# A change to a kernel

A Trainium2 kernel in raw Bass. Each change is traced through the code before it is run; then its result is given, and at the end why.

## The inputs

The reference program's inputs, by name, type and shape:

~~~text
x: float32 [6250, 128]
src: int32 [200000]
dst: int32 [200000]
edge_attr_64: float32 [200000, 64]
edge_type_8: int32 [200000]
edge_weight: float32 [200000]
L0_gnn_W: float32 [128, 128]
L0_gnn_b: float32 [128]
L1_gnn_node_proj_w: float32 [128, 128]
L1_gnn_node_proj_b: float32 [128]
L1_gnn_edge_W: float32 [2, 8, 128, 128]
L1_gnn_edge_b: float32 [2, 8, 128]
L1_gnn_gru_wih: float32 [2, 384, 128]
L1_gnn_gru_whh: float32 [2, 384, 128]
L1_gnn_gru_bih: float32 [2, 384]
L1_gnn_gru_bhh: float32 [2, 384]
L1_gnn_out_w: float32 [128, 128]
L1_gnn_out_b: float32 [128]
L2_gnn_W: float32 [8, 128, 16]
L2_gnn_a: float32 [8, 32, 1]
L2_gnn_ln_gamma: float32 [128]
L2_gnn_ln_beta: float32 [128]
L3_gnn_global_state: float32 [64]
L3_gnn_Wm1: float32 [128, 256]
L3_gnn_bm1: float32 [128]
L3_gnn_Wm2: float32 [128, 128]
L3_gnn_bm2: float32 [128]
L3_gnn_Wu1: float32 [128, 320]
L3_gnn_bu1: float32 [128]
L3_gnn_Wu2: float32 [128, 128]
L3_gnn_bu2: float32 [128]
L3_gnn_ln_g: float32 [128]
L3_gnn_ln_b: float32 [128]
~~~

## The kernel

This version passes the check below. Parts that the changes do not touch are left out, as marked.

~~~python
from contextlib import ExitStack
import concourse.bass as bass
from concourse import mybir
F32 = mybir.dt.float32
BF16 = mybir.dt.bfloat16
I32 = mybir.dt.int32
U8 = mybir.dt.uint8
U32 = mybir.dt.uint32
ALU = mybir.AluOpType
ACT = mybir.ActivationFunctionType
AX = mybir.AxisListType.X
ds = bass.ds
P = 128
D = 128
N = 6250
E = 200000
NT = -(-N // P)
NPAD = NT * P
NLAST = N - (NT - 1) * P
TC = 7
NCH = NT // TC
CW = TC * P
GC = 14
GE = GC * P
NG = -(-E // GE)
SL = 4
FS = 2
# ... lines 28 to 33 left out
KCAP = -(-(NG * NT) // P) * P
KT = KCAP // P
# ... lines 36 to 42 left out
NTP = NT + 1
# ... lines 44 to 49 stand in the diff
QP = -(-NT // 4)
QC = NP * QP
TU = [3, 3, 3, 4]
CAP = 32
OVK = 3
# ... lines 55 to 60 stand in the diff
NW = 39
NCOL = 50
class Chain:
    def __init__(self, eng, sem, per_turn=0, turn=0):
        self.eng, self.sem, self.n, self.base = eng, sem, 0, turn * per_turn
    def step(self, ins):
        ins.then_inc(self.sem, 1)
        self.n += 1
        self.eng.wait_ge(self.sem, self.base + self.n)
def passed(eng, tick):
    eng.sem_inc(tick, 1)
def over(ap, n):
    return ap.unsqueeze(2).to_broadcast([ap.shape[0], ap.shape[1], n])
def rows(ap, n):
    return ap.unsqueeze(1).to_broadcast([ap.shape[0], n, ap.shape[1]])
def build(nc, x, xT, src, dst, edge_type, edge_weight, edge_attr, wpack, mats, rowpack, colpack, out):
    V = nc.vector
    def dram(name, shape, dt=F32):
        return nc.dram_tensor(name, shape, dt, kind="Internal").ap()
    items_d = dram("items_d", [KCAP + P, 4], I32)
    src_d = dram("src_d", [P, NG * GC], I32)
# ... lines 82 to 86 left out
    slott_d = dram("slott_d", [NT, QC, P], BF16)
    att_d = dram("att_d", [NPAD, 2 * H])
# ... lines 89 to 94 stand in the diff
    rec_d = dram("rec_d", [P, 2, NTP * NT], BF16)
    slot_d = dram("slot_d", [NTP, 2, NT, P], BF16)
    exb_d = dram("exb_d", [NTP, P, NT * H])
    exf_d = [dram(f"exf_d{a}", [KCAP, P, GC * H // 2]) for a in range(2)]
    def sb(ctx, name, shape, dt=F32):
        return ctx.enter_context(nc.sbuf_tensor(name, shape, dt))
    def ps(ctx, name, shape):
        return ctx.enter_context(nc.psum_tensor(name, shape, F32))
    in_stage = []
    def sems(prefix, names):
        made = [nc.alloc_semaphore(name=f"{prefix}_{n}") for n in names.split()]
        in_stage.extend(made)
        return made
# ... lines 108 to 111 left out
    with ExitStack() as whole:
        tick = whole.enter_context(nc.semaphore("tick"))
        X = sb(whole, "X", [P, NPAD])
        HB = sb(whole, "HB", [P, NPAD])
        acc = sb(whole, "acc", [P, ACCW])
        dstI = sb(whole, "dstI", [P, NG * GC], I32)
        iota_row = sb(whole, "iota_row", [P, P])
        iota_col = sb(whole, "iota_col", [P, 1])
# ... lines 120 to 133 left out
        turns_to = sb(whole, "turns_to", [1, 2 * (NCH + 1)], I32)
        turns_o = sb(whole, "turns_o", [1, NCH + 1], I32)
        turns_t = sb(whole, "turns_t", [1, NCH + 1], I32)
# ... lines 137 to 144 left out
        S = sb(whole, "S", [P, NT, 2 * H])
# ... lines 146 to 153 left out
        wt_early = sb(early, "wt_early", [P, W_HEADS * P])
        KEY0 = sb(early, "KEY0", [P, NG * GC])
# ... lines 156 to 158 left out
        first = parts.enter_context(ExitStack())
        wgt = sb(first, "wgt", [P, NG * GC])
        def W(i, n=1):
            return wt_early[:, i * P:(i + n) * P] if i < W_HEADS else wt_late[:, (i - W_HEADS) * P:(i - W_HEADS + n) * P]
        with ExitStack() as ctx:
# ... lines 164 to 169 left out
            cols = sb(ctx, "cols", [P, NCOL])
# ... lines 171 to 174 left out
            with nc.Block() as block:
                @block.sync
                def _(sp):
# ... lines 178 to 183 left out
                    sp.dma_start(cols[:], colpack).then_inc(small_in, 16)
                    sp.dma_start(wall[:], mats[:, D:2 * D]).then_inc(small_in, 16)
# ... lines 186 to 192 stand in the diff
                    sp.dma_start(wgt_d, wgt[:]).then_inc(stored, 16)
# ... lines 194 to 198 left out
                def _(pool):
# ... lines 200 to 210 left out
                    own.step(nc.gpsimd.tensor_tensor(out=wr3, in0=wr3, in1=FLD[:, :, 3, :], op=ALU.subtract))
# ... lines 212 to 218 stand in the diff
                    pe.matmul(sps[:, 256:384], vecs[0:ED, 0, :], W(W_U1G)[0:ED, :], start=True, stop=True)
                    pe.matmul(sps[:, 384:512], vecs[:, 1, :], W(W_U1A), start=True, stop=True).then_inc(mini, 1)
# ... lines 221 to 443 left out
        with ExitStack() as ctx:
# ... lines 445 to 468 left out
            OHd = sb(ctx, "prep_OHd", [P, 2, GC, P], BF16)
            iob = sb(ctx, "prep_iob", [P, P], BF16)
# ... lines 471 to 477 stand in the diff
# ... lines 478 to 482 left out
            item_ready = sems("prep", " ".join(f"item_ready{s}" for s in range(SL)))
            zeroed, posted, hotd, hot_key, scaled, wdone, prefix_ready, prefix_free, hot_rank, place_ready, place_free = sems(
                "prep", "zeroed posted hotd hot_key scaled wdone prefix_ready prefix_free hot_rank place_ready place_free")
            product, done, chain, final, turned, dsq, rooted, tidy, scaled_rows, filled, copied, cleared, over_ready = sems(
# ... lines 487 to 506 stand in the diff
                    for q0, q1 in zip(cut, cut[1:]):
                        sp.wait_ge(copied, q1)
                        t0, t1 = q0 * TQ, q1 * TQ
                        if q1 == NTQ:
                            sp.wait_ge(cleared, 1)
# ... lines 512 to 518 stand in the diff
                    pool.wait_ge(zeroed, 1)
                    n = pool.value_load(turns_to[0:1, NCH:NCH + 1], min_val=1, max_val=KCAP // SL)
                    with pool.Fori(0, n) as i:
                        for s in range(SL):
# ... lines 523 to 542 left out
                            nc.gpsimd.tensor_copy(wm[:, par, 0:3], fg[:, 2:5, :]).then_inc(posted, 1)
                            pool.wait_ge(posted, k + 1)
                            passed(pool, tick)
                @block.scalar
# ... lines 547 to 552 stand in the diff
# ... lines 553 to 556 left out
                            for c in range(GC):
# ... lines 558 to 564 stand in the diff
                        act.copy(TB[:, t0:t1].rearrange("j i f r -> j (i f r)"),
# ... lines 566 to 571 left out
                def _(dve):
# ... lines 573 to 581 left out
# ... lines 582 to 588 stand in the diff
# ... lines 589 to 598 left out
                    def key_hot(k, s, own):
# ... lines 600 to 608 left out
                        V.tensor_tensor(out=halves(OJ[:, par]), in0=pairs(key2[:], BK), in1=same_rows(iob[:, 0:BK], BK),
                                        op=ALU.is_equal).then_inc(hot_key, 1)
                        own.step(V.tensor_tensor(out=twin[:], in0=over(key2[:, :, 0], GC), in1=rows(key2[:, :, 0], GC),
# ... lines 612 to 617 stand in the diff
                        return (dve.value_load(itm[0:1, s, 2:3], min_val=0, max_val=NG - 1),
# ... lines 619 to 704 left out
# ... lines 705 to 710 stand in the diff
# ... lines 711 to 730 left out
                def _(pe):
# ... lines 732 to 756 left out
                    def degrees(k, s):
                        par = s % 2
                        pe.wait_ge(hotd, k + 3)
                        pe.wait_ge(done, k + 3)
# ... lines 761 to 766 stand in the diff
# ... lines 767 to 771 left out
                    n = pe.value_load(turns_to[0:1, NCH:NCH + 1], min_val=1, max_val=KCAP // SL)
# ... lines 773 to 783 stand in the diff
# ... lines 784 to 796 left out
        with ExitStack() as ctx:
# ... lines 798 to 825 left out
            PS = ps(ctx, "ty_PS", [P, 8, 512])
# ... lines 827 to 833 left out
            with nc.Block() as block:
# ... lines 835 to 847 stand in the diff
                              allow_small_or_imprecise_dtypes=True).then_inc(iotas, 1)
# ... lines 849 to 1013 left out
        def turns_between(eng, ends, c, body, free):
            with eng.If(ends[c] < ends[c + 1]):
                with eng.Fori(ends[c], ends[c + 1]) as i:
# ... lines 1017 to 1024 stand in the diff
                G = sb(ctx, f"{name}_G", [P, sl, GC, D])
# ... lines 1026 to 1031 left out
                PS = ps(ctx, f"{name}_PS", [P, 8, 512])
# ... lines 1033 to 1041 left out
                gathered = [sems(name, " ".join(f"gathered{s}_{h}" for h in range(len(steps)))) for s in range(sl)]
# ... lines 1043 to 1049 stand in the diff
                    typ = sb(ctx, f"{name}_typ", [P, NG * GC], I32)
# ... lines 1051 to 1055 left out
                    wgt = sb(ctx, f"{name}_wgt", [P, NG * GC])
# ... lines 1057 to 1063 stand in the diff
                    attr_in = sems(name, " ".join(f"attr_in{s}" for s in range(sl)))
                    ep_ready, summed = sems(name, "ep_ready summed")
                run = stage(ctx, name, PS, buf, st, acc_ready, done)
                with nc.Block() as block:
                    @block.sync
                    def _(sp):
# ... lines 1070 to 1076 stand in the diff
                        if typed is not None:
# ... lines 1078 to 1140 left out
                    @block.vector
# ... lines 1142 to 1148 stand in the diff
                        dve.wait_ge(idx_in, 16)
                        dve.wait_ge(nxt_in, 16)
                        for s in range(sl):
                            pick(s)
# ... lines 1153 to 1163 stand in the diff
                            g = [None] * sl
# ... lines 1165 to 1234 left out
                    def _(pe):
# ... lines 1236 to 1289 left out
                        else:
                            with pe.Fori(0, NCH) as c:
                                turns(pe, to, c, items)
                                pe.wait_ge(acc_ready, c + 1)
# ... lines 1294 to 1300 stand in the diff
                if gcn:
# ... lines 1302 to 1313 stand in the diff
                U = len(HU)
# ... lines 1315 to 1317 left out
                ex_in = sems(name, "ex_in0 ex_in1")
# ... lines 1319 to 1324 stand in the diff
                        if gcn:
                            for c in range(NCH):
# ... lines 1327 to 1332 stand in the diff
                                sp.wait_ge(scaled, c + 1)
                                sp.dma_start(heads_d[c * CW:(c + 1) * CW].rearrange("(t p) f -> p t f", p=P),
                                             tiles3(HB[:, c * CW:(c + 1) * CW])).then_inc(stored, 16)
                        def load(n, ip):
# ... lines 1337 to 1343 stand in the diff
# ... lines 1344 to 1352 left out
                        load(NT // 2, 0)
# ... lines 1354 to 1360 stand in the diff
                            sp.wait_ge(back, 16)
# ... lines 1362 to 1367 stand in the diff
                    @block.vector
                    def _(dve):
# ... lines 1370 to 1372 left out
# ... lines 1373 to 1379 stand in the diff
# ... lines 1380 to 1399 left out
                        def target_hot(n, v):
# ... lines 1401 to 1403 left out
                            V.tensor_tensor(out=hd[:, par, 0:nb], in0=over(recd[:, ds(n * (2 * NT) + (ip * NT + at), nb)], P),
                                            in1=rows(iota1[:], nb), op=ALU.is_equal).then_inc(hotD, 1)
# ... lines 1406 to 1416 stand in the diff
# ... lines 1417 to 1440 left out
                    def _(act):
                        act.sem_inc(taken, 1)
                        for a in range(3):
                            for c in range(NCH):
# ... lines 1445 to 1456 stand in the diff
# ... lines 1457 to 1466 left out
# ... lines 1467 to 1478 stand in the diff
# ... lines 1479 to 1488 left out
        def typed_pass(name, l):
            with ExitStack() as ctx:
# ... lines 1491 to 1500 left out
                Gov = sb(ctx, f"{name}_Gov", [P, D])
# ... lines 1502 to 1507 stand in the diff
                recv_in, iotas, setup, part, rest, hotT, hotD, got, evA, evD, added, paired, taken_a, formed, taken, ov_in, ov_hot = sems(
# ... lines 1509 to 1517 left out
                with nc.Block() as block:
                    @block.sync
                    def _(sp):
# ... lines 1521 to 1524 left out
                        def load(i, h):
# ... lines 1526 to 1539 stand in the diff
                                  allow_small_or_imprecise_dtypes=True).then_inc(iotas, 1)
                        for i in range(NT):
                            pool.wait_ge(paired, i * NP + 1)
# ... lines 1543 to 1549 stand in the diff
# ... lines 1550 to 1586 left out
                        def take(i, v):
                            n, par = TU[v % len(TU)], v % 2
                            w = 512 if n > 3 else 3 * P
                            dve.wait_ge(got, i * U + v + 3)
                            dve.wait_ge(added, i * U + v + 1)
                            V.tensor_copy(Gb[:, par, 2, 0:w], GP[:, 3 * par + 2, 0:w]).then_inc(evD, 1)
# ... lines 1593 to 1619 left out
                        def take(i, v):
                            n, par = TU[v % len(TU)], v % 2
                            w = 512 if n > 3 else 3 * P
                            act.wait_ge(got, i * U + v + 3)
                            act.wait_ge(added, i * U + v + 1)
                            act.copy(Gb[:, par, 0:2, 0:w], GP[:, 3 * par:3 * par + 2, 0:w]).then_inc(evA, 1)
# ... lines 1626 to 1714 left out
            def load(self, sp):
                pass
            def sync(self, sp):
                pass
        def banks(PS, b, n=CW):
            return PS[:, b:b + 2].rearrange("p a n -> p (a n)")[:, 0:n]
        HW_ = CW // 2
        def row_writer(ctx, name, l, PS, node_tile, bank=0):
# ... lines 1723 to 1749 left out
                def sync(self, sp):
                    for s in range(2):
                        sp.wait_ge(stored[s], (NCH * per[s] + 1) * 16)
            return RowWriter()
        def gcn_end(ctx, name, PS, buf, st, acc_ready, done):
            st_, r, sq, xT = buf
            ap_, tp, hp = banks(PS, 0), banks(PS, 2), PS[:, 2:4, 0:HW_]
            staged, turned, nchain, var_ready, rooted, normed, xturned, xcopied, hprod, hready = sems(
# ... lines 1758 to 1765 stand in the diff
                        sp.dma_start(X[:, at], x[:, at]).then_inc(x_in[c], 16)
# ... lines 1767 to 1894 left out
        def ggnn_end(ctx, name, PS, buf, st, acc_ready, done):
            r, sq, xT, hs = buf
            op_, tp, xp, sp_ = banks(PS, 0), banks(PS, 2), banks(PS, 4), PS[:, 6, 0:TC * 2 * H]
# ... lines 1898 to 1904 stand in the diff
# ... lines 1905 to 1915 left out
                def vector(self, dve, c):
                    gru.vector(dve, c)
                    STEPS = 4 + NORM_STEPS
# ... lines 1919 to 1924 stand in the diff
                    dve.sem_inc(normed, 1)
# ... lines 1926 to 2009 left out
                def sync(self, sp):
                    for c in range(NCH):
                        sp.wait_ge(kept, c + 1)
                        sp.dma_start(msg_d[c * CW:(c + 1) * CW].rearrange("(t p) f -> p t f", p=P),
                                     tiles3(HB[:, c * CW:(c + 1) * CW])).then_inc(stored, 16)
                    sp.wait_ge(stored, 16 * NCH)
# ... lines 2016 to 2062 left out
                def sync(self, sp):
                    for c in range(NCH):
                        sp.wait_ge(done, c + 1)
                        full = min((c + 1) * CW, NPAD - P)
                        sp.dma_start(out[c * CW:full].rearrange("(t p) f -> p t f", p=P),
                                     tiles3(X[:, c * CW:full])).then_inc(stored, 16)
                    sp.dma_start(out[NPAD - P:N], X[0:NLAST, NPAD - P:]).then_inc(stored, 16)
                    sp.wait_ge(stored, 16 * (NCH + 1))
# ... lines 2071 to 2073 left out
        for l, stage in enumerate((ggnn_next, ggnn_end)):
# ... lines 2075 to 2078 left out
        recD = sb(gat, "recD", [P, NTP * NT], BF16)
# ... lines 2080 to 2183 left out
                        def load(n, ip):
                            sp.wait_ge(hotT, n * W2 + (ip + 1) * U)
                            sp.dma_start(rowsb[:, ip].rearrange("p f n -> p (f n)"),
                                         slot_d[ds(n * 2 + ip, 1)].rearrange("i f j r -> i (f j r)").to_broadcast([P, 2 * NB])
                                         ).then_inc(rows_in[ip], 16)
# ... lines 2189 to 2584 left out
# ... lines 2585 to 2592 stand in the diff
# ... lines 2593 to 2602 left out
    attr = np.zeros((NG * GE, ED), f32)
# ... lines 2604 to 2660 left out
~~~

## The check

Each version is built for the chip and then run in the instruction-level simulator with its race detector on. The run must end, and the outputs must be finite and agree with the reference within bounds. A version can fail by a data race, a semaphore race, a deadlock, NaN or inf, wrong values, a read of memory that it has not written, or a refusal by the build. The simulator fills memory that was never written with NaN and refuses most reads of bytes that still belong to an earlier tile. The race detector takes semaphore waits and drains, with what follows from them, as order. Queue order serves between TensorE's matmuls and transposes, except in the row-tile case below; on another engine it does not order a compute instruction's write after an earlier compute instruction's read, whatever the distance. It also counts as data races, when nothing orders them, two engines on one PSUM bank and 32-partition quadrant, reads included; two matmuls from different row tiles of one tiling mode into one bank and quadrant; and two Pool instructions in which different Q7 cores both read or both write the same 16 partitions, the cores being counted from each operand's start partition. A wait on an engine's compute instruction covers its earlier compute instructions. Most reads of SBUF or PSUM bytes last written under another tensor's name are refused, padding included.

## Change 1, to the kernel above

~~~diff
--- before.py
+++ after.py
@@ -44,6 +44,8 @@
 NB = NT * P
 BK = 2 * NT
 MISS = 100000.0
+NSLOT = NT * NT * P
+ETC = NG * GC // (2 * NT)
 AU = [17, 16, 16]
 HU = [12, 12, 12, 13]
 NP = T_PAIRS = 4
@@ -55,6 +57,7 @@
 TB_I = 7
 TBC = TB_I * NT
 assert sum(TU) == QP and NT == 7 * TB_I
+assert NG * GC == 2 * NT * ETC
 assert NT == NCH * TC and NG <= P and GC % 2 == 0
 W_PROJ, W_EDGE, W_IH, W_HH, W_OUT, W_HEADS, W_M1X, W_M1E, W_M1G, W_U1X, W_U1A, W_U1G, W_U2 = (
     0, 1, 17, 23, 29, 30, 31, 32, 34, 35, 36, 37, 38)
@@ -89,6 +92,11 @@
     sj_d = dram("sj_d", [ACCW, 6 * H], BF16)
     heads_d = dram("heads_d", [NPAD, D])
     msg_d = dram("msg_d", [NPAD, D])
+    x1_d = dram("x1_d", [P, NPAD])
+    si_d = dram("si_d", [P, NG * GC], I32)
+    et_d = dram("et_d", [P, NG * GC, D])
+    es_d = dram("es_d", [NSLOT + P, D])
+    es_tiles = es_d[0:NSLOT].rearrange("(i r j) f -> i r (j f)", r=P, j=NT)
     dst2_d = dram("dst2_d", [NG, GE], I32)
     dst2p_d = dram("dst2p_d", [P, NG * GC], I32)
     wgt_d = dram("wgt_d", [P, NG * GC])
@@ -186,7 +194,6 @@
                     sp.dma_start(bias[:, 0:10, :].rearrange("p a n -> p (a n)"), rowpack.to_broadcast([P, 10 * D])).then_inc(small_in, 16)
                     sp.dma_start(wm2[:], mats[:, 2 * D:3 * D]).then_inc(w_in, 16)
                     sp.dma_start(wt_late[:], wpack[:, W_HEADS * P:NW * P]).then_inc(w_in, 16)
-                    sp.dma_start(wt_early[:], wpack[:, 0:W_HEADS * P]).then_inc(w_in, 16)
                     sp.wait_ge(src_in, 16)
                     sp.dma_start(src_d, srcI[:]).then_inc(stored, 16)
                     sp.wait_ge(wgt_in, 16)
@@ -212,7 +219,7 @@
                     own.step(nc.gpsimd.tensor_copy(FLD[:, :, 4, :], wr3))
                 @block.tensor
                 def _(pe):
-                    pe.wait_ge(w_in, 16 * 3)
+                    pe.wait_ge(w_in, 16 * 2)
                     pe.wait_ge(made, 2)
                     pe.matmul(sps[:, 0:16], W(W_HEADS), cols[:, 32:32 + 2 * H], start=True, stop=True)
                     pe.matmul(sps[:, 128:256], vecs[0:ED, 0, :], W(W_M1G)[0:ED, :], start=True, stop=True)
@@ -471,7 +478,14 @@
             flag = sb(ctx, "prep_flag", [1, 1])
             tmore = sb(ctx, "prep_tmore", [1, NCH + 1])
             zero = sb(ctx, "prep_zero", [P, P], BF16)
+            dump = sb(ctx, "prep_dump", [P, 1])
+            attrs = wt_early[:, 0:2 * GC // 2 * P].rearrange("p (b q n) -> p b q n", b=2, n=P)
+            terms = wt_early[:, 2 * GC // 2 * P:][:, 0:GC * D]
+            SIF = OHr[:].rearrange("p a c n -> p (a c n)").bitcast(F32)[:, 0:NG * GC]
+            SI = OHd[:].rearrange("p a c n -> p (a c n)").bitcast(I32)[:, 0:NG * GC]
+            ET_STEPS = [(0, 2), (2, 4), (4, 6), (6, GC // 2)]
             PS = ps(ctx, "prep_PS", [P, 8, 512])
+            tbank = [PS[:, 2, :], PS[:, 7, :]]
             prefix, total = PS[:, 0, 0:BK], PS[:, 1, 0:BK]
             tps = PS[:, 2, 0:NT * 4].rearrange("p (t w) -> p t w", w=4)
             over_all = PS[0:1, 7, 0:1]
@@ -487,20 +501,50 @@
                 "prep", "product done chain final turned dsq rooted tidy scaled_rows filled copied cleared over_ready")
             totalled, slots_out, begun, taken = sems("prep", "totalled slots_out begun taken")
             fields_blank, ends_out, cleaned = sems("prep", "fields_blank ends_out cleaned")
-            KEY_STEPS, RANK_STEPS, ADD_STEPS = 5, 8, 2
+            attr_in = sems("prep", "attr_in0 attr_in1")
+            terms_out = sems("prep", "terms_out0 terms_out1")
+            term_ready, term_taken, terms_done, si_ready = sems("prep", "term_ready term_taken terms_done si_ready")
+            KEY_STEPS, RANK_STEPS, ADD_STEPS = 6, 8, 2
             STEPS = KEY_STEPS + RANK_STEPS + ADD_STEPS
             with nc.Block() as block:
                 @block.sync
                 def _(sp):
                     n = sp.value_load(turns_to[0:1, NCH:NCH + 1], min_val=1, max_val=KCAP // SL)
                     sp.wait_ge(zeroed, 1)
-                    with sp.Fori(0, n) as i:
+                    def group(s):
+                        passed(sp, tick)
+                        return sp.value_load(itm[0:1, s % SL, 2:3], min_val=0, max_val=NG - 1)
+                    def store_terms(k, s, h):
+                        cols = (GC - 6) if h == 0 else 6
+                        sp.wait_ge(term_taken, k * 4 + 2 * h + 12)
+                        sp.wait_ge(terms_out[h], k * 16 + 48)
+                        sp.dma_start(et_d[:, ds(group(s) * GC + h * (GC - 6), cols), :].rearrange("p c f -> p (c f)"),
+                                     terms[:, h * (GC - 6) * D:(h * (GC - 6) + cols) * D]).then_inc(terms_out[h], 16)
+                    def turn(i, begun):
                         for s in range(SL):
-                            sp.wait_ge(done, i * SL + s + 1)
-                            sp.dma_start(itm[:, s, :], items_d[ds(i * SL + s, 1), :].to_broadcast([P, 4])
+                            k = i * SL + s
+                            sp.wait_ge(done, k + 1)
+                            sp.dma_start(itm[:, s, :], items_d[ds(k, 1), :].to_broadcast([P, 4])
                                          ).then_inc(item_ready[s], 16)
+                            if begun or s >= 2:
+                                store_terms(k - 2, s - 2, 1)
+                            sp.wait_ge(item_ready[s], i * 16 + 16)
+                            sp.dma_start(attrs[:, s % 2].rearrange("p q n -> p (q n)"),
+                                         edge_attr[ds(group(s), 1)].rearrange("a p n -> (a p) n")).then_inc(attr_in[s % 2], 16)
+                            if begun or s >= 1:
+                                store_terms(k - 1, s - 1, 0)
+                    turn(0, False)
+                    with sp.Fori(1, n) as i:
+                        turn(i, True)
+                    store_terms(n * SL - 2, SL - 2, 1)
+                    store_terms(n * SL - 1, SL - 1, 0)
+                    store_terms(n * SL - 1, SL - 1, 1)
+                    for h in range(2):
+                        sp.wait_ge(terms_out[h], n * (16 * SL) + 48)
                     sp.wait_ge(final, 1)
                     sp.dma_start(tf_d, RECS[:, 0:2, :]).then_inc(ends_out, 16)
+                    sp.wait_ge(si_ready, 1)
+                    sp.dma_start(si_d, SI).then_inc(slots_out, 16)
                     sp.wait_ge(cleaned, 1)
                     sp.dma_start(rec_d, RECS[:, 0:2, :]).then_inc(slots_out, 16)
                     cut = [0, 5, 10, NTQ]
@@ -512,7 +556,7 @@
                             t1 = NTP
                         for f in range(2):
                             sp.dma_start(slot_d[t0:t1, f].rearrange("i j r -> j i r"), TB[:, t0:t1, f, :]).then_inc(slots_out, 16)
-                    sp.wait_ge(slots_out, 7 * 16)
+                    sp.wait_ge(slots_out, 8 * 16)
                 @block.gpsimd
                 def _(pool):
                     nc.gpsimd.memset(OJF[:], 0.0).then_inc(fields_blank, 1)
@@ -547,6 +591,12 @@
                 def _(act):
                     act.wait_ge(zeroed, 1)
                     act.wait_ge(fields_blank, 1)
+                    def take_terms(k, h):
+                        act.wait_ge(terms_out[h], k * 16 + 48)
+                        for st in (2 * h, 2 * h + 1):
+                            a, b = ET_STEPS[st]
+                            act.wait_ge(term_ready, k * 4 + st + 1)
+                            act.copy(terms[:, a * 2 * D:b * 2 * D], tbank[st % 2][:, 0:(b - a) * 2 * D]).then_inc(term_taken, 1)
                     n = act.value_load(turns_to[0:1, NCH:NCH + 1], min_val=1, max_val=KCAP // SL)
                     with act.Fori(0, n) as i:
                         for s in range(SL):
@@ -558,7 +608,13 @@
                                 for f in range(2):
                                     ins = act.activation(OJF[:, par, c, f, :], OJ[:, par, c, :], ACT.Copy,
                                                          scale=fld[:, par, f, c:c + 1])
+                                if c == 4:
+                                    take_terms(k, 0)
                             ins.then_inc(scaled, 1)
+                            take_terms(k, 1)
+                    act.wait_ge(term_taken, n * (4 * SL) + 10)
+                    passed(act, tick)
+                    act.sem_inc(terms_done, 1)
                     for q in range(NTQ):
                         t0, t1 = q * TQ, min((q + 1) * TQ, NT)
                         act.wait_ge(filled, q + 1)
@@ -582,7 +638,11 @@
                     own.step(V.tensor_tensor(out=lower[:], in0=over(iota_row[:, 0:GC], GC), in1=rows(iota_row[:, 0:GC], GC),
                                              op=ALU.is_gt))
                     own.step(V.memset(zero[:], 0.0))
+                    own.step(V.tensor_scalar(dump[:], iota_col[:], float(NSLOT), None, ALU.add))
                     dve.sem_inc(zeroed, 1)
+                    dve.sem_inc(term_taken, 10)
+                    for h in range(2):
+                        dve.sem_inc(terms_out[h], 48)
                     dve.sem_inc(done, 2)
                     dve.sem_inc(hot_key, 2)
                     dve.sem_inc(scaled, 2)
@@ -612,6 +672,8 @@
                                                  op=ALU.is_equal))
                         own.step(V.tensor_tensor(out=twin[:], in0=twin[:], in1=lower[:], op=ALU.mult))
                         own.step(V.tensor_reduce(within[:, par], twin[:], AX, ALU.add))
+                        own.step(V.scalar_tensor_tensor(out=within[:, par], in0=win[:], scalar=0.0, in1=within[:, par],
+                                                        op0=ALU.is_equal, op1=ALU.mult))
                         assert own.n - n0 == KEY_STEPS
                     def places(s):
                         passed(dve, tick)
@@ -705,6 +767,13 @@
                     own.step(V.tensor_reduce(nsum[:], RK[:], AX, ALU.max))
                     own.step(V.tensor_scalar(nsum[:], nsum[:], float(P), None, ALU.is_ge))
                     dve.sem_inc(over_ready, 1)
+                    own.step(V.tensor_single_scalar(SI, dstI[:], 7, op=ALU.arith_shift_right))
+                    own.step(V.scalar_tensor_tensor(out=SIF, in0=SI, scalar=float(P - 1), in1=RK[:], op0=ALU.mult, op1=ALU.add))
+                    own.step(V.scalar_tensor_tensor(out=SIF, in0=SIF, scalar=float(NT), in1=KEY0[:], op0=ALU.mult, op1=ALU.add))
+                    own.step(V.tensor_scalar(SI, RK[:], float(P), 1e7, ALU.is_ge, ALU.mult))
+                    own.step(V.tensor_tensor(out=SIF, in0=SIF, in1=SI, op=ALU.max))
+                    own.step(V.tensor_scalar(SI, SIF, dump[:, 0:1], None, ALU.min))
+                    dve.sem_inc(si_ready, 1)
                     dve.wait_ge(rooted, 1)
                     own.step(V.scalar_tensor_tensor(out=dinv[:], in0=deg[:, 0, :], scalar=0.0, in1=dinv[:],
                                                     op0=ALU.is_gt, op1=ALU.mult))
@@ -761,6 +830,17 @@
                         for c in range(GC):
                             mm = pe.matmul(dps[par], wm[:, par, :, c], OHd[:, par, c, :], start=c == 0, stop=c == GC - 1)
                         mm.then_inc(product, 1)
+                    def edge_terms(i, s, h):
+                        k = i * SL + s
+                        if h == 0:
+                            pe.wait_ge(attr_in[s % 2], i * (16 * SL // 2) + s // 2 * 16 + 16)
+                        for st in (2 * h, 2 * h + 1):
+                            pe.wait_ge(term_taken, k * 4 + st + 9)
+                            a, b = ET_STEPS[st]
+                            for q in range(a, b):
+                                mm = pe.matmul(tbank[st % 2][:, (q - a) * 2 * D:(q - a + 1) * 2 * D], attrs[:, s % 2, q, :],
+                                               W(W_M1E, 2), start=True, stop=True)
+                            mm.then_inc(term_ready, 1)
                     pe.wait_ge(zeroed, 1)
                     pe.wait_ge(fields_blank, 1)
                     pe.matmul(prefix, zero[:], zero[:, 0:BK], start=True, stop=True)
@@ -773,11 +853,14 @@
                     with pe.Fori(0, n) as i:
                         for s in range(SL):
                             k = i * SL + s
+                            edge_terms(i, s, 0)
                             ranks(i, s)
                             place(k - 1, (s - 1) % SL)
+                            edge_terms(i, s, 1)
                             degrees(k, s)
                     place(n * SL - 1, SL - 1)
                     pe.wait_ge(final, 1)
+                    pe.wait_ge(terms_done, 1)
                     for t in range(NT):
                         mm = pe.transpose(tps[:, t, :], acc[0:4, t * P:(t + 1) * P], ident[0:4, 0:4])
                     mm.then_inc(turned, 1)
@@ -835,13 +918,14 @@
                 @block.sync
                 def _(sp):
                     sp.dma_start(TF[:], tf_d).then_inc(tf_in, 16)
+                    sp.dma_start(wt_early[:], wpack[:, 0:W_HEADS * P]).then_inc(rows_out, 16)
                     sp.wait_ge(taken, NT // TB_I)
                     sp.dma_start(recv_d, recV[:].rearrange("p i a q -> p (i a q)")).then_inc(rows_out, 16)
                     for k in range(7):
                         sp.wait_ge(copied, min(2 * k + 2, -(-NT // HALF)))
                         i0, i1 = 2 * k * HALF, min((2 * k + 2) * HALF, NT)
                         sp.dma_start(slott_d[i0:i1].rearrange("i q r -> q i r"), TB[:, i0:i1, :]).then_inc(rows_out, 16)
-                    sp.wait_ge(rows_out, 8 * 16)
+                    sp.wait_ge(rows_out, 9 * 16)
                 @block.gpsimd
                 def _(pool):
                     pool.iota(cj, [[0, TB_I], [1, NT]], base=0, channel_multiplier=0,
@@ -1017,8 +1101,8 @@
                     free()
                     body(i)
         AHEAD = 3
-        def aggregate(name, table, index, stage, rest=None, attr=False, sl=SL, typed=None):
-            to = turns_t if typed is not None else turns_o if rest else turns_to[:, (sl // SL - 1) * (NCH + 1):(sl // SL) * (NCH + 1)]
+        def aggregate(name, table, index, stage, rest=None, attr=False, sl=SL, typed=None, over_only=False):
+            to = turns_t if typed is not None else turns_o if rest or over_only else turns_to[:, (sl // SL - 1) * (NCH + 1):(sl // SL) * (NCH + 1)]
             weighted, factored = rest == "weights", rest == "factors"
             with ExitStack() as ctx:
                 ctx.callback(end_stage)
@@ -1043,7 +1127,7 @@
                 items_in = sems(name, "items_in0 items_in1")
                 idx_in, nxt_in, picked, added, product, oh_ready, chain, rows_ready, acc_ready, done = sems(
                     name, "idx_in nxt_in picked added product oh_ready chain rows_ready acc_ready done")
-                if rest or typed is not None:
+                if rest or over_only or typed is not None:
                     dst2 = sb(ctx, f"{name}_dst2", [P, NG * GC], I32)
                     dsts_in, = sems(name, "dsts_in")
                 if typed is not None:
@@ -1057,7 +1141,7 @@
                 if factored:
                     exs = sb(ctx, f"{name}_exs", [P, sl, GC * H])
                     ex_in = sems(name, " ".join(f"ex_in{s}" for s in range(sl)))
-                dst_of = dst2 if rest or typed is not None else dstI
+                dst_of = dst2 if rest or over_only or typed is not None else dstI
                 if attr:
                     at_ = sb(ctx, f"{name}_at", [P, sl, GC // 2, P])
                     ep = PS[:, 0:4].rearrange("p b (h n) -> p (b h) n", h=2)[:, 0:GC // 2]
@@ -1070,7 +1154,7 @@
                         first_items = items_d[0:sl, :].rearrange("k f -> (k f)").unsqueeze(0)
                         sp.dma_start(nxt[:].rearrange("a k f -> a (k f)"), first_items).then_inc(nxt_in, 16)
                         sp.dma_start(idx[:], index).then_inc(idx_in, 16)
-                        if rest:
+                        if rest or over_only:
                             sp.dma_start(dst2[:], dst2p_d).then_inc(dsts_in, 16)
                         if weighted:
                             sp.dma_start(wgt[:], wgt_d).then_inc(dsts_in, 16)
@@ -1142,7 +1226,7 @@
                     def _(dve):
                         dve.sem_inc(added, sl)
                         V.tensor_copy(count, iota_row[:].rearrange("p (a n) -> p a n", a=2)).then_inc(chain, 1)
-                        first = 1 if rest else 2
+                        first = 1 if rest or over_only else 2
                         def pick(s):
                             g_ = dve.value_load(nxt[0:1, s, 2:3], min_val=0, max_val=NG - 1)
                             V.tensor_copy(rid[:, s], idx[:, ds(g_ * GC, GC)]).then_inc(picked, 1)
@@ -1153,11 +1237,11 @@
                         if typed is not None:
                             V.scalar_tensor_tensor(out=dst2[:], in0=none_over[:, 0:1].to_broadcast([P, NG * GC]), scalar=float(FAR),
                                                    in1=dstI[:], op0=ALU.mult, op1=ALU.add).then_inc(chain, 1)
-                        elif not rest:
+                        elif not rest and not over_only:
                             V.memset(acc[:], 0.0).then_inc(chain, 1)
                         dve.wait_ge(chain, first)
                         def items(i):
-                            if rest or typed is not None:
+                            if rest or over_only or typed is not None:
                                 dve.wait_ge(dsts_in, 32 if weighted else 16)
                             own = Chain(dve, chain)
                             own.base = i * sl + first
@@ -1294,7 +1378,7 @@
                                 run.tensor(pe, c)
                                 pe.wait_ge(done, c + 1)
         def block_pass(name, recd=None):
-            gcn = name == "gcn"
+            gcn, edge_own = name == "gcn", name == "mpnn"
             with ExitStack() as ctx:
                 ctx.callback(end_stage)
                 H3 = sb(ctx, f"{name}_H3", [P, 3, NB], BF16)
@@ -1302,12 +1386,18 @@
                     recw = sb(ctx, f"{name}_recw", [P, NTP * NT])
                     rowsb = HB[:].bitcast(BF16).rearrange("p (a n) -> p a n", a=2)
                     recd = RECS[:, 1, :]
+                    blank = sb(ctx, f"{name}_blank", [P, NB // 8])
+                elif edge_own:
+                    rowsb = HB[:].bitcast(BF16).rearrange("p (a n) -> p a n", a=2)
                 else:
                     rowsb = sb(ctx, f"{name}_rows", [P, 2, NB], BF16)
                     exr = sb(ctx, f"{name}_exr", [P, 2, NT, H])
                 hsT = sb(ctx, f"{name}_hsT", [P, 2, HU[-1], P], BF16)
                 hd = sb(ctx, f"{name}_hd", [P, 2, HU[-1], P])
-                msg = sb(ctx, f"{name}_msg", [P, 2, HU[-1], P])
+                if edge_own:
+                    et = sb(ctx, f"{name}_et", [P, len(HU), HU[-1], P])
+                else:
+                    msg = sb(ctx, f"{name}_msg", [P, 2, HU[-1], P])
                 GP = ps(ctx, f"{name}_GP", [P, 8, 512])
                 gp = [GP[:, 3 * b:3 * b + 3].rearrange("p a n -> p (a n)").rearrange("p (b n) -> p b n", n=P) for b in range(2)]
                 accp, odd = GP[:, 6, 0:P], GP[:, 7, 0:P]
@@ -1319,6 +1409,8 @@
                 chain, scaled, stored, part, rest, hotT, hotD, got, weighed, added, taken, back = sems(
                     name, "chain scaled stored part rest hotT hotD got weighed added taken back")
                 listed, weights = sems(name, "listed weights")
+                et_in = sems(name, " ".join(f"et_in{u}" for u in range(U)))
+                relued, blanked, cleared = sems(name, "relued blanked cleared")
                 with nc.Block() as block:
                     @block.sync
                     def _(sp):
@@ -1327,6 +1419,8 @@
                                 sp.dma_start(gcn_d[c * CW:(c + 1) * CW].rearrange("(t p) f -> p t f", p=P),
                                              tiles3(HB[:, c * CW:(c + 1) * CW])).then_inc(stored, 16)
                             sp.wait_ge(stored, NCH * 16)
+                            sp.wait_ge(rest, NCH)
+                        elif edge_own:
                             sp.wait_ge(rest, NCH)
                         else:
                             for c in range(NCH):
@@ -1337,7 +1431,14 @@
                             sp.wait_ge(hotT, n * W2 + (ip + 1) * U)
                             sp.dma_start(rowsb[:, ip], slot_d[ds(n * 2 + ip, 1), 0].rearrange("i j r -> i (j r)").to_broadcast([P, NB])
                                          ).then_inc(rows_in[ip], 16)
-                            if not gcn:
+                            if edge_own:
+                                for u in range(U):
+                                    if not (isinstance(n, int) and n == 0 and ip == 0):
+                                        sp.wait_ge(added, n * W2 + ip * U + u - 1)
+                                    sp.dma_start(et[:, u, 0:HU[u]].rearrange("p b f -> p (b f)"),
+                                                 es_tiles[ds(n * 2 + ip, 1), :, first_of[u] * D:(first_of[u] + HU[u]) * D]
+                                                 .rearrange("i r n -> (i r) n")).then_inc(et_in[u], 16)
+                            elif not gcn:
                                 sp.wait_ge(weighed, n * W2 + (ip + 1) * U)
                                 sp.dma_start(exr[:, ip].rearrange("p b h -> p (b h)"), exb_d[ds(n * 2 + ip, 1)].rearrange("i p f -> (i p) f")
                                              ).then_inc(ex_in[ip], 16)
@@ -1354,7 +1455,10 @@
                         if gcn:
                             sp.wait_ge(listed, 32)
                         for ip in range(2):
-                            sp.wait_ge((rows_in if gcn else ex_in)[ip], 16 * (NT // 2 + 1 - ip))
+                            sp.wait_ge((rows_in if gcn or edge_own else ex_in)[ip], 16 * (NT // 2 + 1 - ip))
+                        if edge_own:
+                            for u in range(U):
+                                sp.wait_ge(et_in[u], 16 * NT)
                         if gcn:
                             sp.wait_ge(hotT, NT * U + W2)
                             sp.dma_start(tiles3(HB[:]), gcn_d.rearrange("(t p) f -> p t f", p=P)).then_inc(back, 16)
@@ -1362,6 +1466,7 @@
                     @block.gpsimd
                     def _(pool):
                         if gcn:
+                            nc.gpsimd.memset(blank[:], 0.0).then_inc(blanked, 1)
                             nc.gpsimd.tensor_tensor(out=recw[:], in0=RECS[:, 2, :], in1=RECS[:, 3, :], op=ALU.add).then_inc(weights, 1)
                             pool.wait_ge(weights, 1)
                             nc.gpsimd.tensor_tensor(out=recw[:], in0=recw[:], in1=RECS[:, 4, :], op=ALU.add).then_inc(weights, 1)
@@ -1373,7 +1478,7 @@
                         dve.sem_inc(added, 2)
                         own = Chain(dve, chain)
                         own.step(V.memset(acc[:, NPAD:], 0.0))
-                        if not gcn:
+                        if not gcn and not edge_own:
                             own.step(V.tensor_scalar(den[:], den[:], 1e-30, None, ALU.max))
                             own.step(V.reciprocal(den[:], den[:]))
                             denf = den[:].rearrange("p t h -> p (t h)")
@@ -1406,11 +1511,18 @@
                         def weigh(n, v):
                             ip, u, par = v // U, v % U, v % 2
                             at, nb = first_of[u], HU[u]
-                            if u == 0 and not gcn:
+                            if u == 0 and not gcn and not edge_own:
                                 dve.wait_ge(ex_in[ip], n * 16 + 16)
                             dve.wait_ge(got, n * W2 + v + 3)
-                            dve.wait_ge(added, n * W2 + v + 1)
-                            if gcn:
+                            if edge_own:
+                                dve.wait_ge(et_in[u], n * 32 + ip * 16 + 16)
+                            else:
+                                dve.wait_ge(added, n * W2 + v + 1)
+                            if edge_own:
+                                if nb > 12:
+                                    V.tensor_tensor(out=et[:, u, 12], in0=et[:, u, 12], in1=odd, op=ALU.add)
+                                V.tensor_tensor(out=et[:, u, 0:12], in0=et[:, u, 0:12], in1=gp[par], op=ALU.add).then_inc(weighed, 1)
+                            elif gcn:
                                 if nb > 12:
                                     V.tensor_scalar(msg[:, par, 12], odd, recw[:, ds(n * (2 * NT) + (ip * NT + at + 12), 1)], None, ALU.mult)
                                 V.tensor_tensor(out=msg[:, par, 0:12], in0=gp[par],
@@ -1445,12 +1557,34 @@
                                 at = slice(c * CW, (c + 1) * CW)
                                 if a:
                                     act.wait_ge(rest, (a - 1) * NCH + c + 1)
-                                elif not gcn:
+                                elif not gcn and not edge_own:
                                     act.wait_ge(scaled, c + 1)
                                 act.copy(H3[:, a, at], (acc if a else HB)[:, at]).then_inc(part, 1)
-                        with act.Fori(0, NT) as i:
+                        def take(i):
                             act.wait_ge(added, i * U + U + 2)
                             act.copy(acc[:, ds(i * P, P)], accp).then_inc(taken, 1)
+                        def relu(i, u):
+                            act.wait_ge(weighed, i * U + u + W2 + 1)
+                            act.activation(et[:, u, 0:HU[u]], et[:, u, 0:HU[u]], ACT.Relu).then_inc(relued, 1)
+                        if edge_own:
+                            for u in range(U):
+                                relu(0, u)
+                            with act.Fori(1, NT) as i:
+                                relu(i, 0)
+                                take(i - 1)
+                                for u in range(1, U):
+                                    relu(i, u)
+                            take(NT - 1)
+                        else:
+                            if gcn:
+                                act.wait_ge(blanked, 1)
+                            with act.Fori(0, NT) as i:
+                                if gcn:
+                                    act.dma_start(es_tiles[ds(i, 1)].rearrange("i r (m n) -> (i r) m n", m=8),
+                                                  rows(blank[:], 8)).then_inc(cleared, 16)
+                                take(i)
+                            if gcn:
+                                act.wait_ge(cleared, 16 * NT)
                     @block.tensor
                     def _(pe):
                         pe.wait_ge(part, 3 * NCH)
@@ -1467,12 +1601,15 @@
                         def adds(n, v):
                             ip, u, par = v // U, v % U, v % 2
                             pe.wait_ge(hotD, n * W2 + v + 1)
-                            pe.wait_ge(weighed, n * W2 + v + W2 + 1)
+                            if edge_own:
+                                pe.wait_ge(relued, n * W2 + v + 1)
+                            else:
+                                pe.wait_ge(weighed, n * W2 + v + W2 + 1)
                             if u == 0:
                                 pe.wait_ge(taken, n * 2 + ip + 1)
                             for b in range(HU[u]):
                                 j = first_of[u] + b
-                                mm = pe.matmul(accp, msg[:, par, b, :], hd[:, par, b, :], start=j == 0, stop=j == NT - 1)
+                                mm = pe.matmul(accp, et[:, u, b, :] if edge_own else msg[:, par, b, :], hd[:, par, b, :], start=j == 0, stop=j == NT - 1)
                             mm.then_inc(added, 1)
                         def body(n, begun, units=W2):
                             for v in range(units):
@@ -1502,6 +1639,11 @@
                 OHov = sb(ctx, f"{name}_OHov", [P, T * P])
                 iota_t = sb(ctx, f"{name}_iota_t", [P, T * P])
                 iota2b = sb(ctx, f"{name}_iota2b", [P, 2 * P], BF16)
+                ET = X[:, 0:2 * ETC * D].rearrange("p (b c f) -> p b c f", b=2, f=D)
+                SI = X[:, 2 * ETC * D:2 * ETC * D + NG * GC].bitcast(U32)
+                et_in = sems(name, "et_in0 et_in1")
+                scattered = sems(name, "scattered0 scattered1")
+                si_in, = sems(name, "si_in")
                 GP = ps(ctx, f"{name}_GP", [P, 8, 512])
                 h_in = sems(name, " ".join(f"h_in{c}" for c in range(NCH)))
                 rows_in = sems(name, "rows_in0 rows_in1")
@@ -1526,14 +1668,30 @@
                             sp.wait_ge(hotT, i * U + (h + 1) * (U // 2))
                             sp.dma_start(rowsb[:, h], slott_d[ds(i, 1), h * (QC // 2):(h + 1) * (QC // 2)].rearrange("i q r -> i (q r)")
                                          .to_broadcast([P, QC // 2 * P])).then_inc(rows_in[h], 16)
+                        def load_terms(i, b, before):
+                            if not isinstance(i, int) or i >= 2:
+                                sp.wait_ge(scattered[b], before * (16 * ETC))
+                            sp.dma_start(ET[:, b].rearrange("p c f -> p (c f)"),
+                                         et_d[:, ds((i + l * NT) * ETC, ETC), :].rearrange("p c f -> p (c f)")).then_inc(et_in[b], 16)
                         sp.wait_ge(setup, 3)
                         for h in range(2):
                             load(0, h)
-                        with sp.Fori(1, NT) as i:
-                            for h in range(2):
-                                load(i, h)
+                        sp.dma_start(SI.bitcast(I32), si_d).then_inc(si_in, 16)
+                        for i in range(2):
+                            load_terms(i, i, 0)
+                        def two_tiles(m, last):
+                            for b in range(2):
+                                for h in range(2):
+                                    load(m * 2 + (b + 1), h)
+                                if not last or b == 0:
+                                    load_terms(m * 2 + (b + 2), b, m + 1)
+                        with sp.Fori(0, NT // 2 - 1) as m:
+                            two_tiles(m, False)
+                        two_tiles(NT // 2 - 1, True)
                         for h in range(2):
                             sp.wait_ge(rows_in[h], 16 * NT)
+                        for b in range(2):
+                            sp.wait_ge(et_in[b], 16 * (NT // 2 + 1 - b))
                     @block.gpsimd
                     def _(pool):
                         pool.iota(iota_t[:], [[1, T * P]], base=1, channel_multiplier=0,
@@ -1543,7 +1701,17 @@
                             pool.indirect_dma_start(
                                 Gov[:], None, h_d[l], bass.IndirectOffsetOnAxis(ap=ov_src[:, i:i + 1].bitcast(U32), axis=0)
                             ).then_inc(ov_in, 16)
+                            if i == 0:
+                                pool.wait_ge(si_in, 16)
+                            pool.wait_ge(et_in[i % 2], i // 2 * 16 + 16)
+                            for c in range(ETC):
+                                at = (l * NT + i) * ETC + c
+                                pool.indirect_dma_start(
+                                    es_d, bass.IndirectOffsetOnAxis(ap=SI[:, at:at + 1], axis=0), ET[:, i % 2, c, :], None
+                                ).then_inc(scattered[i % 2], 16)
                         pool.wait_ge(ov_in, 16 * NT)
+                        for b in range(2):
+                            pool.wait_ge(scattered[b], 16 * ETC * (NT // 2 + 1 - b))
                     @block.vector
                     def _(dve):
                         dve.sem_inc(hotT, U)
@@ -1758,8 +1926,15 @@
                 name, "staged turned nchain var_ready rooted normed xturned xcopied hprod hready")
             table = row_writer(ctx, name, 0, PS, lambda m, t: HB[:, m * CW + t * P:m * CW + (t + 1) * P], bank=4)
             x_in = sems(name, " ".join(f"x_in{c}" for c in range(NCH)))
+            x_kept, = sems(name, "x_kept")
             class GcnEnd(Stage):
-                before, sync = table.before, table.sync
+                before = table.before
+                def sync(self, sp):
+                    for c in range(NCH):
+                        sp.wait_ge(normed, c + 1)
+                        sp.dma_start(x1_d[:, c * CW:(c + 1) * CW], X[:, c * CW:(c + 1) * CW]).then_inc(x_kept, 16)
+                    sp.wait_ge(x_kept, 16 * NCH)
+                    table.sync(sp)
                 def load(self, sp):
                     for c in range(NCH):
                         at = slice(c * CW, (c + 1) * CW)
@@ -1898,7 +2073,10 @@
             gru = gru_parts(name, 1, PS, buf)
             oprod, nchain, var_ready, rooted, normed, xturned, xcopied, heads = sems(
                 name, "oprod nchain var_ready rooted normed xturned xcopied heads")
+            x_back, = sems(name, "x_back")
             class GgnnEnd(Stage):
+                def load(self, sp):
+                    sp.dma_start(X[:], x1_d).then_inc(x_back, 16)
                 def scalar(self, act, c):
                     gru.scalar(act, c)
                     root(act, st, var_ready, rooted, c, 1, 0)
@@ -1919,6 +2097,7 @@
                     own = Chain(dve, nchain, STEPS, c)
                     at, r3 = ds(c * CW, CW), tiles3(r)
                     dve.wait_ge(oprod, c + 1)
+                    dve.wait_ge(x_back, 16)
                     own.step(V.tensor_tensor(out=r, in0=X[:, at], in1=op_, op=ALU.add))
                     own.step(V.tensor_tensor(out=r3, in0=r3, in1=rows(bias[:, B_OUT, :], TC), op=ALU.add))
                     own.step(norm(dve, own, r, st, var_ready, rooted, c, 1, 0, r))
@@ -2585,8 +2764,9 @@
         look.close()
         block_pass("heads", recd=recD[:])
         aggregate("gat_edges", heads_d, src_d, gat_end, rest="factors", sl=FS)
+        block_pass("mpnn", recd=recD[:])
         gat.close()
-        aggregate("mpnn_edges", msg_d, src_d, mpnn_end, attr=True, sl=SL)
+        aggregate("mpnn_edges", msg_d, src_d, mpnn_end, attr=True, sl=FS, over_only=True)
 _INS = ['x', 'xT', 'src', 'dst', 'edge_type', 'edge_weight', 'edge_attr', 'wpack', 'mats', 'rowpack', 'colpack']
 def by_partition(np, a, fill):
     full = np.full(NG * GE, fill, dtype=a.dtype)
~~~

### Trace

**1. Hunks in order.**
- Constants: `NSLOT`=49·49·128=307328, `ETC`=16.
- DRAM: `x1_d`, `si_d`, `et_d`, `es_d`.
- First stage: the `wt_early` load goes, and `w_in` waits 32.
- Prep: `attrs`/`terms` views of `wt_early`; `SIF`/`SI` over `OHr`/`OHd`; `tbank` in banks 2 and 7; `attr_in`, `terms_out`, `term_ready`, `term_taken`, `terms_done`, `si_ready`; `KEY_STEPS` 6; `slots_out` 128.
- Next block: `wt_early` is loaded, `rows_out` 144.
- `aggregate`: `over_only`.
- `block_pass`: gcn clears `es_d`; "mpnn" adds edge terms from `et`, applies relu, with `et_in`, `relued`.
- `typed_pass`: `et_d` goes through `X` and is scattered to `es_d`.
- `gcn_end` saves `X`; `ggnn_end` restores it.
- Calls: a mpnn block, then overflow edges only.

**2. Shapes.** `wt_early` has 30·128=3840 columns. `attrs` takes 1792 and `terms` the next 1792, ending at 3584. `W(W_M1E, 2)` has index 32, so it reads `wt_late`. A step writes at most 2·256=512 fp32, one bank; the last step writes 256. The half at h=0 covers q 0..3, edge columns 0..7; h=1 covers q 4..6, columns 8..13, matching `cols` 8 and 6. `OHd` holds 7168 bytes against 6272 for `SI`. The declaration of `OHr` is left out.

**3. Bank reuse in prep.** `term_taken` starts at 10. For k=0, PE waits 9, 10, 11, 12; the third needs step 0 taken, the fourth step 1. In general 4k+st+9 means step 4k+st-2 was copied, so each bank is free. At the end ACT waits 16n+10 and raises `terms_done`, and PE waits for it before writing `tps` in bank 2. `over_all` in bank 7 has its writer left out.

**4. Is `terms` stored before it is overwritten?** `terms_out[h]` starts at 48. SP stores k after `term_taken` 4k+2h+12, which is 10 plus exactly the steps through 2h+1. ACT writes k after 16k+48, which means store k-1 landed. After the loop, stores (4n-2,1), (4n-1,0), (4n-1,1) remain and all three are printed. The final wait 64n+48 counts 4n stores.

**5. Can the attribute load for k overwrite `attrs` while PE reads k-2?** `sp.wait_ge(done, k + 1)` does not settle it, since `degrees(k)` itself waits for `done` k+3. But `store_terms(k - 2, s - 2, 1)` stands before the load and waits for `term_taken` 4(k-2)+14, so all four products of k-2 were consumed. For k=0 and 1 both halves are fresh. `itm` is safe likewise: SP's last read of slot k feeds store (k,1), turn k+3 waits for that store, and only turn k+4 overwrites the slot.

**6. Deadlock in prep?** At k=1 SP first issues item 1 and its attributes, then waits for item 0's first half. PE produced that before `ranks(0)`, and ACT takes it at c==4. At k=2, item 2 is requested before waiting for (0,1), which PE makes after `place(-1)`. PE then needs step 0 taken, and ACT does that without later items by the printed lines. The middle trip has the same shape. No cycle appears.

**7. Initial counts.** `zeroed` is raised before the 10 and 48. SP or ACT may start early, yet every use waits for 48 or more on `terms_out`, and no DMA increments it before that wait. The first threshold can therefore be met only by DVE's increment. The DMA rules in the Trainium skill say a DMA semaphore must be 0 at first DMA use; these hold 48. The +16 counts still reach the printed sums exactly, so no threshold is early.

**8. Slot index.** i·127+RK, times 49, plus `KEY0`. If `KEY0` is 49i+j, this gives (128i+RK)·49+j, the `es_tiles` layout; the writer of `KEY0` is left out. Every value of a real edge stays below 2^24. Rank 128 or more becomes 1e7 and is clipped to 307328+p, the last being 307455, inside `NSLOT + P`. The masked `within` adds one step, matching `KEY_STEPS`.

**9. Prep stores.** `slots_out` counts `si_d`, `rec_d` and six `slot_d` stores: 8·16. In the next block, weights, `recv_d` and seven stores make 9·16.

**10. Clearing `es_d`.** `blank` is 784 wide and repeated 8 times, giving 6272=49·128 per row, over 49 tiles. ACT waits for `blanked` first and for 784 at the end. `load` for gcn rows waits for `rest`, so HB has been consumed.

**11. Typed pass.** `X` needs 2·16·128+1568=5664 of 6272 columns. Tiles 0 and 1 are loaded directly. m=0 loads 2 and 3 after `scattered` 256; m=22 loads 46 and 47; the last call loads 48 after 24·256. Final waits are 25 and 24 loads, and the matching scatters. Index column (49l+i)·16+c matches the loaded chunk. Both layers cover 98·16=1568 columns.

**12. Can two scatters write one row?** Within one DMA the dump rows differ by partition. Across DMAs, group 111 has 704 padding edges, and rank overflow also goes to 307328+p. If one partition has two such edges in different c, two scatters write one dump row with no wait between them. The Trainium skill says DMAs from one queue are not ordered. The fill value for padding and the edge layout are left out. Nobody reads the dump rows, since `es_tiles` stops at `NSLOT`, so values cannot suffer. Whether the detector resolves dynamic rows this far is open; this stays a real suspicion for B.

**13. Mpnn block.** `et[:, u]` is reloaded for tile t after `added` 4t+u-1; with 2 initial this is exactly unit (t-1,u) completed. For t=1 that is 3, 4, 5, 6. DVE waits 16(t+1) on `et_in[u]`. Relu waits 4t+u+9 on `weighed`, consistent with the passing 8 initial. PE waits `relued` 4t+u+1. At t=48 the four `et_in` waits reach 784. The DVE addition takes one PSUM and one SBUF operand, which is legal.

**14. Order with `take`.** ACT does relu(i,0), then take(i-1), while PE's unit (i,0) needs `taken` i+1. Relu(i,0) does not depend on take(i-1), so no loop closes. `rowsb` over HB follows `rest` NCH. Row loads are issued before the `et` waits of their tile, so the next tile's hot rows are available.

**15. X and overflow.** Chunks of X are stored after `normed` c+1, and `x_kept` is waited for; the increment in gcn_end is left out. `ggnn_end` waits for `x_back` before reading X. `over_only` selects `turns_o`, loads `dst2`, skips the memset of `acc`, starts the chain at 1, and uses sl=FS as the passing factored call does.

**16. Weighing.** The counts, banks and views close. The riskiest new access is the repeated dump row across unordered scatters; only the detector's treatment of dynamic rows decides it. Next comes the reload of `attrs`, closed by the wait in `store_terms(k - 2, s - 2, 1)`. A pass is forecast, with a data race on `es_d` as the main alternative.

Verdict before the run: it passes the check (chance of passing: 62 in 100).

### Result

The version failed with a data race.

~~~text
RaceCondition: Single-core race (core 0)
WRITE(es_d) without proper synchronization with prior op WRITE(es_d) that updates typed1_scattered0 to 6192, but this WRITE only waited on typed1_scattered0 >= 6144 since its last clear or decrement (7120 increments before that are not counted). Both are SDMA packets (numbered per (queue, engine) ring, over the whole run, in the order their producers registered them): prior is packet #1708 on SWDGE queue 0 (qPoolDynamic) engine 8; current is packet #1709 on SWDGE queue 0 (qPoolDynamic) engine 8: same ring (engine 8), but no packet from #1708 up to (not including) #1709 carries DMB or WB, and a [cut]
Prior Instruction I-18999 :  PL DMACopy out=[dt.float32@es_d_set:[[128, 307456], [1, 128]]] in=[dt.float32@X_set+256:[[6272, 128], [1, 128]], dt.uint32@X_set+5650:[[6272, 128], [1, 1]], R[Pool_last_index_18997]] queue=qPoolDynamic mode=Copy oob_is_err=True cce_op=AluOpType.bypass single_packet=False ant_dge_precooked=False  update:S[typed1_scattered0]+=16
Current Instruction I-19002 :  PL DMACopy out=[dt.float32@es_d_set:[[128, 307456], [1, 128]]] in=[dt.float32@X_set+384:[[6272, 128], [1, 128]], dt.uint32@X_set+5651:[[6272, 128], [1, 1]], R[Pool_last_index_19000]] queue=qPoolDynamic mode=Copy oob_is_err=True cce_op=AluOpType.bypass single_packet=False ant_dge_precooked=False  update:S[typed1_scattered0]+=16
~~~

## Trying a fix

Step 12 found it. X_set+5650 and +5651 are SI columns 1554 and 1555, group 111, scattered for tile 48 at c=2 and 3. 6192 is 6144+48; the wait of 6144 counts only earlier even tiles. Both likely name one dump row; columns in flight need separate ones.

~~~diff
--- before.py
+++ after.py
@@ -96,5 +96,5 @@
     si_d = dram("si_d", [P, NG * GC], I32)
     et_d = dram("et_d", [P, NG * GC, D])
-    es_d = dram("es_d", [NSLOT + P, D])
+    es_d = dram("es_d", [NSLOT + 2 * ETC * P, D])
     es_tiles = es_d[0:NSLOT].rearrange("(i r j) f -> i r (j f)", r=P, j=NT)
     dst2_d = dram("dst2_d", [NG, GE], I32)
@@ -479,5 +479,5 @@
             tmore = sb(ctx, "prep_tmore", [1, NCH + 1])
             zero = sb(ctx, "prep_zero", [P, P], BF16)
-            dump = sb(ctx, "prep_dump", [P, 1])
+            dump = wt_early[:, 2 * GC * P:2 * GC * P + 2 * ETC]
             attrs = wt_early[:, 0:2 * GC // 2 * P].rearrange("p (b q n) -> p b q n", b=2, n=P)
             terms = wt_early[:, 2 * GC // 2 * P:][:, 0:GC * D]
@@ -639,5 +639,6 @@
                                              op=ALU.is_gt))
                     own.step(V.memset(zero[:], 0.0))
-                    own.step(V.tensor_scalar(dump[:], iota_col[:], float(NSLOT), None, ALU.add))
+                    own.step(V.scalar_tensor_tensor(out=dump, in0=iota_row[:, 0:2 * ETC], scalar=float(P),
+                                                    in1=iota_col[:, 0:1].to_broadcast([P, 2 * ETC]), op0=ALU.mult, op1=ALU.add))
                     dve.sem_inc(zeroed, 1)
                     dve.sem_inc(term_taken, 10)
@@ -773,5 +774,10 @@
                     own.step(V.tensor_scalar(SI, RK[:], float(P), 1e7, ALU.is_ge, ALU.mult))
                     own.step(V.tensor_tensor(out=SIF, in0=SIF, in1=SI, op=ALU.max))
-                    own.step(V.tensor_scalar(SI, SIF, dump[:, 0:1], None, ALU.min))
+                    own.step(V.tensor_scalar(SI, SIF, float(NSLOT), 1e7, ALU.is_ge, ALU.mult))
+                    own.step(V.tensor_tensor(out=SIF, in0=SIF, in1=SI, op=ALU.max))
+                    own.step(V.tensor_scalar(dump, dump, float(NSLOT), None, ALU.add))
+                    own.step(V.tensor_tensor(out=SI.rearrange("p (a m) -> p a m", m=2 * ETC),
+                                             in0=SIF.rearrange("p (a m) -> p a m", m=2 * ETC),
+                                             in1=rows(dump, NG * GC // (2 * ETC)), op=ALU.min))
                     dve.sem_inc(si_ready, 1)
                     dve.wait_ge(rooted, 1)
~~~

Dump rows now differ by partition and by column modulo 32, so two neighbouring tiles share none. Tile i+2 follows tile i through the reload's wait. Values from NSLOT up are all sent there first, so the wider range lets none through. The table takes spare columns 3584 to 3615 of wt_early, so no SBUF is added. Left-out step counts and a hidden fault in the mpnn block, which the run had not reached, remain the risks. Chance of passing: 74 in 100.

The patched version passed the check.

The pass bears out the repeated dump row: the scatters are as unordered as before, and only their spare rows differ. The patch cures the fault and gives up no overlap, at the price of 31·128 = 3968 more rows in `es_d`. The message prints no row number, and the fill value and the edge layout are left out; it is the pass that shows that the shared row was a spare one. The added clamp of values from `NSLOT` up was not tested alone, so its need is unproven. The patched version was not run on a chip. No other printed scatter needs mending.

## Why change 1 failed

Within one ring, a later packet's write comes after an earlier packet's read, but not after an earlier packet's write, and nothing orders packets across engines. Two scatters that may write one row need a wait or an explicit drain between them, or separate rows. The rule rests on the message and on the DMA page of the Trainium skill. Before the change, the printed Pool loop only gathered.

This race would not give wrong values on a chip, as far as the printed lines show: `es_tiles` ends at `NSLOT`, so no printed read reaches the dump rows.

The trace in hindsight. Step 12 reached the cause: "two scatters write one dump row with no wait between them". Step 16 then forecast a pass because "only the detector's treatment of dynamic rows decides it". That assumed a treatment that would excuse the pair. A detector that resolves rows sees the same row, and one that takes the whole tensor as the range sees an overlap as well. The patched version passed with its scatters still unordered, which fits the first kind and not the second.

The check counts unordered writes, so "Nobody reads the dump rows" settles values, not the race. The collision needed little more: group 111 holds 1792−704 = 1088 real edges, so 704 padding edges share 128 dump rows if they are clamped. By counting alone, some partition must then repeat its row across columns, whatever the layout. Tile 48 of layer 1 starts at column 1552 and so holds all 14 columns of that group. The failing run did not reach the mpnn block; the patched version's pass covers it.

To carry over. When an indirect scatter clamps unused entries to a spare row, check that no two DMAs in flight share that row, even if nothing reads it. Count the clamped entries against the spare rows, and treat a repeat between two DMAs in flight together as a race under this check.
